# A change to a kernel

A Trainium2 kernel in raw Bass. Each change is traced through the code before it is run; then its result is given, and at the end why.

## The inputs

From the reference program:

~~~python
kernel_name = 'mk_gnn_resnorm_d1_gnn_r32_89f8e5'
_drawn_inputs = setup_inputs
def setup_inputs(seed: int=0):
    np.random.seed(seed)
    _w = jnp.asarray
    def _rec_inputs():
        import jax
        import jax.numpy as jnp
        _gk = jax.random.key(seed)
        x = -0.0002117 + 1 * jax.random.normal(jax.random.fold_in(_gk, 1), (10000, 512), jnp.float32)
        src = jax.random.randint(jax.random.fold_in(_gk, 2), (10000,), 0, 10000, jnp.int32)
        dst = jnp.minimum((10000 * jax.random.uniform(jax.random.fold_in(_gk, 3), (10000,)) ** 2.0).astype(jnp.int32), 9999)
        _o = jnp.argsort(dst, stable=True)
        src = src[_o]
        dst = dst[_o]
        return (x, src, dst)
    x, src, dst = _rec_inputs()
    def _L0_gnn_setup():
        import jax, jax.numpy as jnp
        import numpy as np
        from functools import partial
        N_NODES = 50000
        N_EDGES = 5000
        D = 512
        N_LAYERS = 8
        LN_EPS = 1e-05
        def _layer_norm(x, g, b):
            mu = jnp.mean(x, axis=-1, keepdims=True)
            var = jnp.mean(jnp.square(x - mu), axis=-1, keepdims=True)
            return (x - mu) * jax.lax.rsqrt(var + LN_EPS) * g + b
        key = jax.random.key(seed)
        ks = jax.random.split(key, 4)
        features = jax.random.normal(ks[0], (N_NODES, D), dtype=jnp.float32)
        src = jax.random.randint(ks[1], (N_EDGES,), 0, N_NODES, dtype=jnp.int64)
        dst = jax.random.randint(ks[2], (N_EDGES,), 0, N_NODES, dtype=jnp.int64)
        Ws = jax.random.normal(ks[3], (N_LAYERS, D, D), dtype=jnp.float32) * (1.0 / np.sqrt(D))
        bs = jnp.zeros((N_LAYERS, D), dtype=jnp.float32)
        ln_g = jnp.ones((N_LAYERS, D), dtype=jnp.float32)
        ln_b = jnp.zeros((N_LAYERS, D), dtype=jnp.float32)
        return {'features': features, 'src': src, 'dst': dst, 'Ws': Ws, 'bs': bs, 'ln_g': ln_g, 'ln_b': ln_b}
    _L0_gnn_all = _L0_gnn_setup()
    _L0_gnn_in = {k: v for k, v in _L0_gnn_all.items() if k in ('Ws', 'bs', 'ln_g', 'ln_b')}
    del _L0_gnn_all
    return {'x': x, 'src': src, 'dst': dst, 'L0_gnn_Ws': _L0_gnn_in['Ws'], 'L0_gnn_bs': _L0_gnn_in['bs'], 'L0_gnn_ln_g': _L0_gnn_in['ln_g'], 'L0_gnn_ln_b': _L0_gnn_in['ln_b']}
def setup_inputs(seed=0):
    import zlib
    import numpy as np
    out = dict(_drawn_inputs(seed))
    spreads = {'L0_gnn_bs': (0.0, 0.1), 'L0_gnn_ln_g': (1.0, 0.2), 'L0_gnn_ln_b': (0.0, 0.1)}
    factors = {}
    for name, (base, spread) in spreads.items():
        noise = np.random.default_rng([zlib.crc32(name.encode()), seed]).standard_normal(out[name].shape)
        drawn = base * np.exp(spread * noise) if base else spread * noise
        out[name] = jnp.asarray(drawn.astype(out[name].dtype))
    for name, factor in factors.items():
        out[name] = (out[name] * factor).astype(out[name].dtype)
    return out
~~~

## The kernel

This version passes the check below. Parts that the changes do not touch are left out, as marked.

~~~python
import concourse.bass as bass
from concourse import mybir
from contextlib import ExitStack
N = 10000
E = 10000
D = 512
LAYERS = 8
EPS = 1e-5
P = 128
KB = D // P
ET = P - 1
NE = 80
NR = 80
PADDED = NR * P
GS = 5
# ... lines 16 to 21 left out
FS = 8
LATE = 4
COLS = 8
LEVELS = 3
SETS = LEVELS + 2
NC = 2 * SETS
SLACK = 768
ROWS = PADDED + 1024
# ... lines 30 to 36 left out
CH = NE // CT
HT = 16
G = 4
LOOKUPS = LEVELS + 4
REAL = LEVELS
KEPT = {0: 0, 1: 1, 2: 2, 4: 3, 5: 4, 6: 5}
BY_SRC = (REAL, LEVELS + 2, LEVELS + 3)
VALUE_NO = (1, 2, 3, 1, 4, 5, 6)
LC = LAYERS - 1
# ... lines 46 to 52 left out
def done(n):
    return n + PRIME
# ... lines 55 to 62 left out
def build(nc, x, src, dst, dst_prev, dst_row, Ws, bs, ln_g, ln_b, out):
# ... lines 64 to 70 left out
    with ctx:
        def sb(n, s, d=f32):
            return ctx.enter_context(nc.sbuf_tensor(n, s, d))
        def sem(n):
            return ctx.enter_context(nc.semaphore(n))
        agg_t = sb("agg_t", [P, KB, PADDED])
        with nc.sbuf_tensor("dst_low_digits", [P, (NE - HT) // G, P, G], bf16) as kept_digits:
            dst_lo_a = kept_digits
# ... lines 79 to 86 stand in the diff
        s_lo = sb("s_lo", [P, 2, KB, P], f32r)
        sb("rows_made", [P, 2, D])
        co_vec_t = sb("constant_vectors", [P, D], f32r)
        sb("rows_rest", [P, UN - 7, D])
        made = [rows[:, 4, :], rows[:, 5, :]]
        gam, bet = rows[:, 8, :], rows[:, 9, :]
        with nc.sbuf_tensor("sel", [P, GS, P], f32) as selections:
            sel = selections
        sb("sel_first", [P, GS - TRIO, P])
# ... lines 96 to 102 stand in the diff
        by_tile = sb("by_tile", [P, 2, NT + AHEAD])
        wgt, rel = by_tile[:, 0, :], by_tile[:, 1, :]
        q0 = sb("q0", [1, NT], i32)
        lay_t = sb("lay_t", [1, LAYERS], i32)
# ... lines 107 to 115 stand in the diff
        ps_y = [ctx.enter_context(nc.psum_tensor(f"ps_y{i}", [P, D], f32)) for i in range(2)]
        ps_z = ctx.enter_context(nc.psum_tensor("ps_z", [P, D], f32))
        ps_l = [ps_g[:, 2 * i:2 * i + 2, :, :].rearrange("p a k n -> p (a k n)") for i in range(2)]
        ps_f = [ps_g[:, i, :, :].rearrange("p k n -> p (k n)") for i in range(GS)]
# ... lines 120 to 126 stand in the diff
            if d is not f32:
                flat = flat.bitcast(d)
            if len(shape) == 3:
# ... lines 130 to 145 left out
        def lent(home, at, shape, d=f32):
# ... lines 147 to 169 left out
        w_ring = [rows[:, 6 + n, :] for n in range(4)]
# ... lines 171 to 174 left out
        only, mixed, plain = part([NR, P]), part([NR, P]), part([NR, P])
# ... lines 176 to 179 left out
        before = part([NR, NC])
# ... lines 181 to 199 left out
        spot, Space.at = Space.at, Space.at - 2 * words([P, 2, CE], bf16)
        p_b, p_g, p_z = [part([LC, D]) for _ in range(3)]
        Space.at = spot
        Space.at = spot - 2 * words([P, 2, CE], bf16)
        v_hi = part([LC, 3, D], f32r)
        Space.at = spot
# ... lines 206 to 222 left out
        after, Space.at = Space.at, spot
# ... lines 224 to 228 left out
        after, Space.at = Space.at, spot
# ... lines 230 to 233 left out
        Space.at = spot
# ... lines 235 to 237 left out
        Space.at = over
        cls, scans = part([NR, NC, P]), part([NR, NC, P])
        spot, Space.at = Space.at, over
# ... lines 241 to 244 left out
        Space.at = spot
# ... lines 246 to 252 left out
        GX = 4
        Space.at = (GX - 1) * PADDED + (NR // GX - 1) * D
# ... lines 255 to 257 left out
        def final_rows(t, n):
            at = t // GX * D
# ... lines 260 to 266 left out
        uw_in = [sem(f"u_weights_in{k}") for k in range(4)]
# ... lines 268 to 299 left out
        fill_st = sem("row_factors_filled")
        co_in = sem("constant_factors_in")
        co_pe = sem("constant_products_done")
        co_h = sem("constant_gelu_done")
# ... lines 304 to 333 left out
        v_step = sem("vector_steps")
        p_step = sem("pool_setup_steps")
# ... lines 336 to 343 left out
        ev_ok = sem("sums_kept")
        edge_ok = sem("first_column_added")
        raw_in = [sem(f"w_chunk_in{k}") for k in range(2)]
# ... lines 347 to 372 stand in the diff
        hf_in = [sem(f"h_tile_in{k}") for k in range(FS)]
        f_sum = sem("residual_added")
        f_st = sem("final_stats")
# ... lines 376 to 382 left out
        def within(value, low, high):
            return nc.s_assert_within(value, low, high,
                                      skip_runtime_bounds_check_because="ranks and counts of N nodes and E edges bound it")
        def layer_counts(eng, L, earlier=None):
# ... lines 387 to 397 left out
        def column(eng, t, first_row):
            row = eng.value_load(q0[0:1, bass.ds(t, 1)], min_val=SLACK, max_val=ROWS)
# ... lines 400 to 406 left out
        QUADS = NR // GX
        TILES = [(t, P if t < FULL else TAIL) for t in range(FULL + 1)]
        ENDS = [1, 2, 4] + list(range(GX + GX, FULL - 2, GX)) + [FULL - 2, FULL + 1]
        GROUPS = list(zip([0] + ENDS[:-1], ENDS))
        def places(g):
            first = GROUPS[g][0] % (2 * FS)
            return slice(first, first + GROUPS[g][1] - GROUPS[g][0])
        @block.sync
        def _(sp):
# ... lines 416 to 422 stand in the diff
                sp.dma_start(w_ring[n], Ws[1, n * P:(n + 1) * P, :]).then_inc(uw_in[n], 16)
            sp.wait_ge(rows_clear, 1)
# ... lines 425 to 431 stand in the diff
              .then_inc(fill_st, 16)
            def clear(h):
                sp.dma_start(h.rearrange("(a p) n -> p a n", p=P),
                             zero_row.unsqueeze(1).to_broadcast([P, ROWS // P, D])).then_inc(h_clear, 16)
            clear(hbufs[0])
            sp.wait_ge(sc_ok, LEVELS * CH)
            sp.wait_ge(sturned, 4 * CH)
            sp.dma_start(l_b, bs[1:LAYERS, :]).then_inc(lb_in, 16)
            sp.dma_start(l_g, ln_g[1:LAYERS, :]).then_inc(lb_in, 16)
# ... lines 441 to 450 stand in the diff
            sp.wait_ge(vh_ok, 1)
            for n in (0, 3):
                kinds = min(3, KINDS - n)
                sp.dma_start(vec_d[1:LAYERS, n:n + kinds, :], v_hi[:, 0:kinds, :].bitcast(f32)).then_inc(vec_st, 16)
            sp.wait_ge(vl_ok, 1)
            for n in (0, 3):
                kinds = min(3, KINDS - n)
                sp.dma_start(vec_d[1:LAYERS, KINDS + n:KINDS + n + kinds, :], v_lo[:, 0:kinds, :].bitcast(f32)).then_inc(vec_st, 16)
# ... lines 459 to 461 left out
            sp.dma_start(abc_b, abc_d.partition_broadcast(P)).then_inc(ab_in, 16)
# ... lines 463 to 465 left out
            with sp.Fori(0, chunks) as c:
                for n, made_ok, halves in ((0, fh_ok, fac_hi), (3, fl_ok, fac_lo)):
                    sp.wait_ge(made_ok, c * 2 + 2)
                    sp.sem_inc(sp_tick, 1)
# ... lines 470 to 472 left out
            sp.sem_inc(sp_tick, 1)
            sp.sem_inc(fac_all, 1)
            sp.wait_ge(fill_st, 48)
# ... lines 476 to 478 left out
            sp.wait_ge(q0_ok, 1)
            rb = place(sp, 3, ROWS)
# ... lines 481 to 488 stand in the diff
                pairs, its, _, pb, ib, _ = counts
                base = pb * 2
                first_row = rb if L > 0 else qb
# ... lines 492 to 499 stand in the diff
                sp.dma_start(bet, ln_b[L, :].partition_broadcast(P)).then_inc(gb_in, 16)
                if L + 1 < LAYERS:
                    counts = layer_counts(sp, L + 1, counts)
                if L + 1 < LAYERS:
                    for q in range(2):
                        weights(L + 1, q)
                    with sp.Fori(0, pairs) as pair:
                        c = pair * 2
                        for k in range(2):
                            j = base + c
                            sp.wait_ge(h_ok, done(j + k + 1))
                            sp.sem_inc(sp_tick, 1)
                            sp.dma_start(hbufs[L % 2][bass.ds(within(first_row + (c + k) * P, 0, ROWS - P), P), :], made[k])\
                              .then_inc(h_st[k], 16)
# ... lines 514 to 516 left out
            def load(q):
                sp.dma_start(agg_t[:, :, bass.ds(q * D, D)],
                             x[bass.ds(q * D, D), :].rearrange("(k p) n -> p k n", p=P)).then_inc(x_in, 16)
            sp.wait_ge(lo_ok, done(base + late + 1))
            sp.sem_inc(sp_tick, 1)
            with sp.Fori(spare, QUADS - 1) as q:
                load(q)
            with sp.Fori(0, spare) as q:
                sp.wait_ge(lo_ok, done(base + q * GX + GX))
                sp.sem_inc(sp_tick, 1)
                load(q)
            sp.wait_ge(lo_ok, done(base + pairs * 2 + 2))
            sp.sem_inc(sp_tick, 1)
            at = (QUADS - 1) * D
            for k in range(FULL % GX):
                sp.dma_start(agg_t[:, k, at:at + D], x[at + k * P:at + k * P + P, :]).then_inc(x_in, 16)
# ... lines 533 to 538 left out
        def _(pool):
# ... lines 540 to 542 left out
            g.iota(ramp, pattern=[[1, P], [0, G]], base=0, channel_multiplier=0,
                   allow_small_or_imprecise_dtypes=True).then_inc(p_step, 1)
            g.memset(zero_row, 0.0).then_inc(rows_clear, 1)
            g.memset(ident_f, 0.0).then_inc(p_step, 1)
            g.memset(ones, 1.0).then_inc(p_step, 1)
            g.memset(before_p, 1.0).then_inc(p_step, 1)
            g.iota(node_i, pattern=[[1, P]], base=0, channel_multiplier=P).then_inc(p_step, 1)
            g.iota(iota_i, pattern=[[1, P]], base=0, channel_multiplier=0).then_inc(p_step, 1)
            pool.wait_ge(p_step, 6)
            g.affine_select(out=ident_f, in_=ident_f, compare_op=ALU.not_equal, fill=1.0, base=0,
                            pattern=[[-1, P]], channel_multiplier=1).then_inc(p_step, 1)
# ... lines 554 to 563 stand in the diff
            g.tensor_tensor(upto_b, before_p, ident_f, ALU.add).then_inc(p_step, 1)
            g.memset(c_cols, 0.0).then_inc(p_step, 1)
# ... lines 566 to 577 left out
            pool.wait_ge(h_st[0], 16)
# ... lines 579 to 649 left out
            for n in range(KB):
                pool.wait_ge(wh_ok, n + 1)
                g.tensor_tensor(w_lo[:, n, :], w_ring[n], w_hi[:, n, :].bitcast(f32), ALU.subtract).then_inc(w_ok, 1)
            pool.wait_ge(vh_ok, 1)
            pool.wait_ge(deg_ok, 1)
            g.tensor_tensor(v_lo, l_v, v_hi.bitcast(f32), ALU.subtract).then_inc(vl_ok, 1)
            pool.wait_ge(vec_st, 64)
            pool.wait_ge(w_ok, done(KB))
# ... lines 658 to 688 left out
            def low(j, c, k):
                pool.wait_ge(hi_ok, done(j + 1))
                pool.sem_inc(tick, 1)
# ... lines 692 to 700 stand in the diff
                base, nb = pb * 2, pairs * 2
                low(base, 0, 0)
                low(base + 1, 1, 1)
                with pool.Fori(0, pairs - 1) as pair:
                    c = pair * 2
                    for k in range(2):
                        low(base + c + k + 2, c + k + 2, k)
                        inverse(base + c + k, k)
                inverse(base + nb - 2, 0)
                inverse(base + nb - 1, 1)
            def stored(n):
                for k in range(2):
                    pool.wait_ge(h_st[k], 16 + n * 8)
                    pool.sem_inc(tick, 1)
            counts, rb = layer_counts(pool, 0), place(pool, 3, ROWS)
# ... lines 716 to 741 left out
            for q, (first, last) in enumerate(GROUPS):
                for t, n in TILES[first + FS:last + FS]:
# ... lines 744 to 746 left out
                g.tensor_tensor(f_rstd[:, own], f_var[:, own], mhalf[:, :].to_broadcast([P, own.stop - own.start]),
                                ALU.pow).then_inc(f_rs, 1)
# ... lines 749 to 755 stand in the diff
                steps[0] += 1
# ... lines 757 to 763 stand in the diff
            v.memset(sum_q, 0.0).then_inc(v_step, 1)
            v.memset(wgt[:, NE:], 0.0).then_inc(v_step, 1)
            v.memset(rel[:, NE:], 0.0).then_inc(v_step, 1)
            v.memset(row_past, 0.0).then_inc(v_step, 1)
            v.memset(outs_c, 0.0).then_inc(v_step, 1)
            steps[0] += 10
            dve.wait_ge(v_step, steps[0])
            for arrived, ends_i, n in ((h_st[1], dst_i, 2), (h_st[0], src_i, 0)):
# ... lines 772 to 777 left out
            dve.wait_ge(p_step, 1)
            for n, high, low in ((2, dst_hi, None), (0, src_hi, src_lo)):
                for c in range(NE // HT):
                    own, packs = slice(c * HT, c * HT + HT), slice(c * HT // G, (c + 1) * HT // G)
                    if n == 2:
                        kept, at = dst_low(packs.start)
# ... lines 784 to 786 left out
                    for hot, digit, digits in ((high[:, packs, :, :], n, NR), (low_c, n + 1, P)):
                        form = [P, HT // G, digits, G]
                        v.tensor_tensor(hot, ramp[:, 0:digits, :].unsqueeze(1).to_broadcast(form),
                                        packed(hilo[:, digit, own]).unsqueeze(2).to_broadcast(form), ALU.is_equal)\
                         .then_inc(hot_ok, 1)
            dve.wait_ge(prm_in, 48)
            v.bn_stats(b_stats, p_b).then_inc(v_step, 1)
# ... lines 794 to 805 stand in the diff
            steps[0] += 3
            dve.wait_ge(prev_in, 16)
            link(v.tensor_tensor(is_new, dst_i, prev_i, ALU.not_equal))
# ... lines 809 to 812 left out
            link(v.tensor_copy(ins, ps_y[1][0:NR, 0:P]))
# ... lines 814 to 940 left out
            last = KEPT[LEVELS + 1]
# ... lines 942 to 1059 left out
            first_tile, first_mixed, rb = place(dve, 0, NE), place(dve, 1, NE), place(dve, 3, ROWS)
# ... lines 1061 to 1121 left out
            with dve.Fori(0, chunks) as c:
# ... lines 1123 to 1144 left out
                for n, factor in ((1, root), (0, vari)):
                    dve.wait_ge(fh_ok, c * 2 + (2 - n))
                    dve.sem_inc(dve_tick, 1)
                    v.tensor_tensor(fac_lo[:, n, :, :], factor, fac_hi[:, n, :, :].bitcast(f32), ALU.subtract).then_inc(fl_ok, 1)
# ... lines 1149 to 1156 left out
            def zero_tail(at):
                v.tensor_copy(agg_t[:, :, bass.ds(at * P, 2 * P)],
                              zcol[:, :].unsqueeze(2).to_broadcast([P, KB, 2 * P])).then_inc(v_tail, 1)
            def sum_stage(L, its, pb, ib, nb, constants):
                base = pb * 2
                dve.wait_ge(lo_ok, done(base))
                dve.sem_inc(dve_tick, 1)
                zero_tail(nb - 2)
                v.memset(agg_t[:, :, 0:1], 0.0).then_inc(zero_ok, 1)
                if L == 0:
# ... lines 1167 to 1169 left out
                    v.tensor_copy(agg_t[:, :, bass.ds(within(rb - qb, 0, PADDED - 1), 1)], zcol[:, :].unsqueeze(2)).then_inc(zero_ok, 1)
                tile, first_row = (first_mixed, rb) if L > 0 else (first_tile, qb)
                def tiles():
                    with dve.Fori(0, its) as group:
                        t = tile_at(tile, group, UN)
                        i = ib * UN + group * UN
                        for k in range(UN):
                            r0 = column(dve, t + k, first_row)
                            select(t + k + AHEAD, k + AHEAD).then_inc(sel_ok, 1)
                            dve.wait_ge(edge_ok, done(i + k))
                            dve.sem_inc(dve_tick, 1)
                            dve.wait_ge(ev_ok, done(i + k + 1))
                            col = agg_t[:, :, bass.ds(r0, 1)]
                            v.tensor_tensor(col, ps_a[k % GS][:, :, 0:1], col, ALU.add).then_inc(edge_ok, 1)
                            if k % GS == GS - 1:
                                indices(L, t + k // GS * GS + UN, k // GS)
                def chunk(q):
                    if q == 0:
                        dve.wait_ge(y_ok, done(base))
# ... lines 1189 to 1209 stand in the diff
                select(tile + AHEAD - 1, AHEAD - 1).then_inc(sel_ok, 1)
                if L > 0:
                    dve.wait_ge(co_h, done((cb + trios) * TRIO))
                    dve.sem_inc(dve_tick, 1)
                tiles()
                if L + 1 < LAYERS:
                    dve.wait_ge(ix_ok, ib * 2 + its * 2 + (L * 2 + 2))
# ... lines 1217 to 1257 stand in the diff
                if L + 1 < LAYERS:
                    counts = layer_counts(dve, L + 1, counts)
                w_stage(L, pairs, pb)
            def add(t, n):
                dve.wait_ge(hf_in[t % FS], 16 * (t // FS + 1))
                own = final_rows(t, n)
                v.tensor_tensor(own, own, rows[0:n, t % FS, :], ALU.add).then_inc(f_sum, 1)
            def spread(t, n):
                dve.wait_ge(f_sum, t + 1)
                v.bn_stats(f_stats[0:n, t % FS, :], final_rows(t, n)).then_inc(f_st, 1)
            def mean(t, n):
                dve.wait_ge(f_st, t + 1)
                v.bn_aggr(f_mean[0:n, t % (2 * FS), :], f_stats[0:n, t % FS, :]).then_inc(f_mv, 1)
# ... lines 1271 to 1277 left out
            for t, n in TILES:
                if t < FULL:
                    add(*TILES[t + 1])
                if t > 0:
                    mean(*TILES[t - 1])
# ... lines 1283 to 1286 left out
            mean(*TILES[FULL])
            shift(len(GROUPS) - 2)
            shift(len(GROUPS) - 1)
# ... lines 1290 to 1296 stand in the diff
            for n in range(2 * CH):
                u, table = n // 2, (dst_hi_t, dst_lo_t)[n % 2]
                rows_n = (NR, P)[n % 2]
                act.wait_ge(turn_ok, n + 1)
                a.activation(table[:, u * CE:u * CE + CE], ps_l[n % 2][0:rows_n, :], ACT.Copy).then_inc(turned, 1)
# ... lines 1302 to 1304 left out
            a.activation(p_b, p_b, ACT.Gelu).then_inc(c_ok, 1)
            def copy(q):
# ... lines 1307 to 1310 left out
                a.activation(stage[:, c % 2, :], ps_l[q % 2], ACT.Copy).then_inc(lk_ev, 1)
            def turn(m):
# ... lines 1313 to 1315 left out
                a.activation(table[:, m // 2 * D:m // 2 * D + D], ps_z[0:rows_n, :], ACT.Copy).then_inc(sturned, 1)
            for q in range(LEVELS * CH):
                for m in turns(q):
                    turn(m)
# ... lines 1320 to 1325 stand in the diff
                    act.wait_ge(lb_in, 48)
                    a.activation(l_u, ps_z[0:LC, :], ACT.Copy).then_inc(u_ev, 1)
                if q == (LEVELS + 3) * CH + ROOT_AT - 1:
                    act.wait_ge(deg_ok, 1)
# ... lines 1330 to 1341 stand in the diff
            chunks = place(act, 5, RUNS)
            with act.Fori(0, chunks) as c:
                act.wait_ge(vari_ok, c + 1)
# ... lines 1345 to 1348 left out
                for n, factor in ((1, root), (0, vari)):
                    act.wait_ge(fac_ok, c * 2 + (2 - n))
                    act.sem_inc(act_tick, 1)
                    a.activation(fac_hi[:, n, :, :], factor, ACT.Copy).then_inc(fh_ok, 1)
            act.preload_act_table(ACT.Gelu)
            def hold(s, n):
                act.wait_ge(s, n)
                act.sem_inc(act_tick, 1)
            first_tile, first_mixed = place(act, 0, NE), place(act, 1, NE)
            qb, rb = place(act, 2, ROWS), place(act, 3, ROWS)
            def constant_trio(L, n, g):
                row = trio_row(rb, g)
                def store(k):
                    hold(co_h, done(n * TRIO + k + 1))
                    act.dma_start(hbufs[L % 2][bass.ds(row + k * P, P), :], co_out[:, k, :]).then_inc(co_st[k], 16)
                for k in range(TRIO):
                    hold(co_pe, n * TRIO + k + 1)
                    hold(co_st[k], n * 16 + 16)
                    a.activation(co_out[:, k, :], ps_co[k], ACT.Gelu).then_inc(co_h, 1)
# ... lines 1368 to 1373 left out
            def sum_stage(L, its, pb, ib):
# ... lines 1375 to 1378 left out
                with act.Fori(0, its) as group:
                    t = tile_at(tile, group, UN)
                    for k in range(UN):
                        i = ib * UN + group * UN
                        r0 = column(act, t + k, first_row)
                        hold(agg_ok, done(i + k + 1))
                        hold(ev_ok, done(i + k))
                        a.activation(agg_t[:, :, bass.ds(r0 + 1, P - 1)], ps_a[k % GS][:, :, 1:P], ACT.Copy)\
                         .then_inc(ev_ok, 1)
# ... lines 1388 to 1418 stand in the diff
                if L > 0:
                    constant_stage(L, trios, cb)
                sum_stage(L, its, pb, ib)
                if L + 1 < LAYERS:
                    counts = layer_counts(act, L + 1, counts)
                w_stage(L, pairs, its, pb, ib)
            def add_eps(q):
                own = places(q)
                act.wait_ge(f_mv, GROUPS[q][1])
                a.activation(f_var[:, own], f_mean[:, own, 1], ACT.Copy, bias=EPS).then_inc(f_ve, 1)
# ... lines 1429 to 1440 left out
        def _(pe):
            mm = nc.tensor.matmul
            for s in (agg_ok, y_ok, ss_mm):
                pe.sem_inc(s, PRIME)
            def dst_low_of(t):
                kept, at = dst_low(t // G)
# ... lines 1447 to 1455 left out
            def turn_dst(u):
                for k, rows_n in enumerate((NR, P)):
                    if u > 0:
                        pe.wait_ge(turned, 2 * u + k - 1)
                    for j in range(CT):
                        t = u * CT + j
                        hot = dst_low_of(t) if k else dst_hi[:, t // G, :, t % G]
                        m = mm(ps_l[k][0:rows_n, j * P:j * P + P], hot, ident_b,
                               start=True, stop=True)
                    m.then_inc(turn_ok, 1)
            def turn_src(m_no):
                hot, rows_n = ((src_hi, NR), (src_lo, P))[m_no % 2]
                if m_no > 0:
                    pe.wait_ge(sturned, m_no)
                for j in range(KB):
# ... lines 1471 to 1477 stand in the diff
            for c in range(NE // HT):
                count(c, src_hi, src_low_of, ps_z, 2 * (NE // HT))
                turn_dst(NE // HT + c)
            def look_up(q):
                n, c = divmod(q, CH)
                values = unreal_b if n == REAL else flags_b if n <= LEVELS + 1 else rank_h[:, n - LEVELS - 2, :]
# ... lines 1484 to 1521 left out
            def multiply(n):
# ... lines 1523 to 1525 left out
                at = n // KB * 8
                mm(ps_z[0:LC, :], c_cols[:, n % KB, at:at + LC], w_ring[n % 4], start=n == 0,
                   stop=n == KB * LC - 1).then_inc(u_mm, 1)
            def lookup(n, between=None):
                first = n * CH
# ... lines 1531 to 1596 left out
            mm(ps_f[3][:, 0:NE], ones_b, new_b, start=True, stop=True).then_inc(rel_ok, 1)
# ... lines 1598 to 1601 left out
            with pe.Fori(0, groups) as group:
                for h in range(2):
                    pe.wait_ge(ss_sel, group * 2 + (h + 1))
                    pe.sem_inc(pe_tick, 1)
# ... lines 1606 to 1609 left out
            mm(sums, ident_b, nothing, start=False, stop=True).then_inc(ss_done, 1)
            def constant_stage(L, pb, trios, cb):
                pe.wait_ge(t_ok, done(pb * 2))
                pe.sem_inc(pe_tick, 1)
                with pe.Fori(0, trios) as g:
                    pe.wait_ge(co_in, (cb + g) * 16 + (L + 1) * 16)
                    pe.sem_inc(pe_tick, 1)
                    for k in range(TRIO):
                        pe.wait_ge(co_h, done((cb + g) * TRIO - TRIO + k + 1))
                        pe.sem_inc(pe_tick, 1)
                        mm(ps_co[k], co_fac[:, k, :], co_vec, start=True, stop=True).then_inc(co_pe, 1)
            def sum_stage(L, its, ib):
                with pe.Fori(0, its) as group:
                    for k in range(UN):
                        i = ib * UN + group * UN
                        pe.wait_ge(sel_ok, i + (L * AHEAD + k + 1))
                        pe.sem_inc(pe_tick, 1)
                        pe.wait_ge(g_in[k], (ib + group + 1) * 16)
                        pe.sem_inc(pe_tick, 1)
                        for b in range(KB):
                            m = mm(ps_a[k % GS][:, b, :], rows[:, k, b * P:(b + 1) * P], sel[:, k % GS, :],
# ... lines 1631 to 1647 stand in the diff
                    for k in range(2):
# ... lines 1649 to 1659 stand in the diff
                        for b in range(KB):
                            m = mm(ps_y[k][:, :], s_lo[:, k, b, :], w_hi[:, b, :], start=False, stop=b == KB - 1)
                        m.then_inc(y_ok, 1)
            counts = layer_counts(pe, 0)
            for L in range(LAYERS):
# ... lines 1665 to 1693 left out
~~~

## The check

Each version is built for the chip and then run in the instruction-level simulator with its race detector on. The run must end, and the outputs must be finite and agree with the reference within bounds. A version can fail by a data race, a semaphore race, a deadlock, NaN or inf, wrong values, a read of memory that it has not written, or a refusal by the build. The simulator fills memory that was never written with NaN and refuses most reads of bytes that still belong to an earlier tile. The race detector takes semaphore waits and drains, with what follows from them, as order. Queue order serves between TensorE's matmuls and transposes, except in the row-tile case below; on another engine it does not order a compute instruction's write after an earlier compute instruction's read, whatever the distance. It also counts as data races, when nothing orders them, two engines on one PSUM bank and 32-partition quadrant, reads included; two matmuls from different row tiles of one tiling mode into one bank and quadrant; and two Pool instructions in which different Q7 cores both read or both write the same 16 partitions, the cores being counted from each operand's start partition. A wait on an engine's compute instruction covers its earlier compute instructions. Most reads of SBUF or PSUM bytes last written under another tensor's name are refused, padding included.

## Change 1, to the kernel above

~~~diff
--- before.py
+++ after.py
@@ -79,8 +79,8 @@
         w_all = sb("w_all", [P, 2, KB, D], f32r)
         w_hi, w_lo = w_all[:, 0, :, :], w_all[:, 1, :, :]
         w_raw = sb("w_raw", [P, 2, D])
-        b_rows = sb("b_rows", [P, D], f32r)
-        b_raw = w_raw
+        b_rows = sb("b_rows", [P, D])[:, :]
+        row_mean = sb("row_means", [P, LAYERS * KB])
         with nc.sbuf_tensor("rows", [P, UN, D], f32) as gathered:
             rows = gathered
         s_hi = sb("s_hi", [P, 2, KB, P], f32r)
@@ -96,7 +96,6 @@
         co_fac_t = sb("constant_factors", [P, TRIO, P], f32r)
         iota = sb("iota", [P, P])
         ones_w = sb("ones_w", [P, P], f32r)
-        negm = sb("negm", [2, 1])
         idx = sb("idx", [P, 2, NT + UN], i32)
         idx_now, idx_h = idx[:, 0, :], idx[:, 1, :]
         idx_f = idx[:, 0, 0:NR]
@@ -107,9 +106,9 @@
         at_t = sb("at_t", [1, 6], i32)
         slot = sb("slot", [P, UN + 2], i32)
         quads_t = slot[0:1, UN:UN + 2]
-        small = sb("small", [P, 25])
-        stats = small[:, 0:12].rearrange("p (a b) -> p a b", b=6)
-        mv = small[:, 12:16].rearrange("p (a b) -> p a b", b=2)
+        small = sb("small", [P, 27])
+        b_now, b_mean = small[:, 0:6], small[:, 12:14]
+        squares = small[:, 25:27]
         var, rstd, mhalf, zcol = small[:, 16:18], small[:, 18:20], small[:, 20:21], small[:, 21:25]
         ps_g = ctx.enter_context(nc.psum_tensor("ps_a", [P, GS, KB, P], f32))
         ps_a = [ps_g[:, i, :, :] for i in range(GS)]
@@ -120,7 +119,7 @@
         ps_r = [ps_f[4][:, 0:CT], ps_y[0][:, 0:CT]]
         ps_co = [ps_y[0][:, :], ps_y[1][:, :], ps_f[3]]
         co_out, co_vec, co_fac = rows[:, 7:10, :], co_vec_t[0:2 * KINDS, :], co_fac_t[0:2 * KINDS, :, :]
-        ps_t = [ps_z[:, :], ps_f[4]]
+        ps_s, ps_q, t_now = [ps_z[:, :], ps_f[4]], ps_f[0], rows[:, 7, :]
         class Space:
             at = 0
         def view(flat, shape, d):
@@ -347,26 +346,28 @@
         b_in = sem("bias_in")
         gb_in = sem("gamma_beta_in")
         w_ok = sem("w_chunk_split")
-        b_ok = sem("bias_split")
+        b_ok = sem("bias_stats_now")
+        bm_ok = sem("bias_mean_made")
+        wm_ok = sem("weight_row_means_made")
+        wc_ok = sem("first_weights_centred")
         hi_ok = sem("high_half_made")
         lo_ok = sem("low_half_made")
         y_ok = sem("product_done")
-        st_ok = sem("stats_made")
+        sq_ok = sem("squares_summed")
         sturn_ok = sem("src_one_hots_turned")
         sturned = sem("turned_src_one_hots_kept")
         act_tick = sem("act_ticks")
         dve_tick = sem("dve_ticks")
-        mv_ok = sem("mean_var_made")
+        sc_made = sem("scaled_by_gamma")
         var_ok = sem("var_eps_made")
         rs_ok = sem("rstd_made")
-        t_ok = sem("centred")
+        t_ok = sem("bias_added")
         u_ok = sem("normalised")
         h_ok = sem("gelu_done")
         h_st = [sem(f"h_stored{k}") for k in range(2)]
         pe_tick = sem("pe_ticks")
         sp_tick = sem("sp_ticks")
         wh_ok = sem("w_high_made")
-        bh_ok = sem("bias_high_made")
         v_tail = sem("tail_cleared")
         zero_ok = sem("column_cleared")
         x_in = sem("x_rows_in")
@@ -416,7 +417,6 @@
             sp.dma_start(dst_i, dst).then_inc(h_st[1], 16)
             sp.dma_start(src_i, src).then_inc(h_st[0], 16)
             sp.dma_start(prev_i, dst_prev).then_inc(prev_in, 16)
-            sp.dma_start(w_raw[0:2, 1, :], bs[0, :].partition_broadcast(2)).then_inc(b_in, 16)
             for tile, table in ((p_b, bs), (p_g, ln_g), (p_z, ln_b)):
                 sp.dma_start(tile, table[0:LC, :]).then_inc(prm_in, 16)
             for n in range(4):
@@ -425,7 +425,7 @@
             sp.wait_ge(v_step, 10)
             for n in range(2):
                 sp.dma_start(coef_d[n * 3:n * 3 + 2, :, 0:SLACK].rearrange("a l (b n) -> (a l) b n", b=2),
-                             b_rows[32:32 + 2 * LC, 0:SLACK // 2].bitcast(f32).unsqueeze(1).to_broadcast([2 * LC, 2, SLACK // 2]))\
+                             b_rows[32:32 + 2 * LC, 0:SLACK // 2].unsqueeze(1).to_broadcast([2 * LC, 2, SLACK // 2]))\
                   .then_inc(fill_st, 16)
             sp.dma_start(coef_d[2, :, :].rearrange("l (p n) -> p l n", n=P),
                          ones_w[0:(SLACK + RUNS * CR) // P, :].bitcast(f32).unsqueeze(1).to_broadcast([(SLACK + RUNS * CR) // P, LC, P]))\
@@ -441,10 +441,12 @@
             sp.dma_start(l_v[:, 2, :], ln_b[1:LAYERS, :]).then_inc(lb_in, 16)
             for n in range(4, KB * LC):
                 sp.wait_ge(u_mm, n - 3)
+                sp.wait_ge(wm_ok, n - 3)
                 sp.dma_start(w_ring[n % 4], Ws[1 + n // KB, n % KB * P:(n % KB + 1) * P, :]).then_inc(uw_in[n % 4], 16)
             sp.wait_ge(rank_ok, 1)
             sp.dma_start(rank_d, idx_f).then_inc(rank_st, 16)
             sp.wait_ge(u_mm, KB * LC)
+            sp.wait_ge(wm_ok, KB * LC)
             for n in range(KB):
                 sp.dma_start(w_ring[n], Ws[0, n * P:(n + 1) * P, :]).then_inc(w0_in, 16)
             clear(hbufs[1])
@@ -481,8 +483,6 @@
             qb = place(sp, 2, ROWS)
             def weights(L, q):
                 sp.wait_ge(w_ok, done(L * KB + q - 1))
-                if q == 0:
-                    sp.wait_ge(b_ok, done(L))
                 sp.dma_start(w_raw[:, q % 2, :], Ws[L, q * P:(q + 1) * P, :]).then_inc(raw_in[q % 2], 16)
             counts = layer_counts(sp, 0)
             for L in range(LAYERS):
@@ -492,8 +492,11 @@
                 if L > 0:
                     for q in range(2, KB):
                         weights(L, q)
-                    sp.wait_ge(w_ok, done(L * KB + KB - 1))
-                    sp.dma_start(b_raw[0:2, 0, :], bs[L, :].partition_broadcast(2)).then_inc(b_in, 16)
+                    sp.wait_ge(t_ok, done(base))
+                    sp.sem_inc(sp_tick, 1)
+                else:
+                    sp.wait_ge(wm_ok, KB * LAYERS)
+                sp.dma_start(b_rows, bs[L, :].partition_broadcast(P)).then_inc(b_in, 16)
                 sp.wait_ge(agg_ok, done(ib * UN + its * UN))
                 sp.sem_inc(sp_tick, 1)
                 sp.dma_start(gam, ln_g[L, :].partition_broadcast(P)).then_inc(gb_in, 16)
@@ -554,10 +557,7 @@
             g.affine_select(out=before_p, in_=before_p, compare_op=ALU.is_gt, fill=0.0, base=0,
                             pattern=[[1, P]], channel_multiplier=-1).then_inc(p_step, 1)
             g.memset(mhalf[:, :], -0.5).then_inc(p_step, 1)
-            g.memset(negm[:, :], -1.0).then_inc(p_step, 1)
-            pool.wait_ge(p_step, 10)
-            g.affine_select(out=negm[:, :], in_=negm[:, :], compare_op=ALU.not_equal, fill=0.0, base=0,
-                            pattern=[[0, 1]], channel_multiplier=1).then_inc(p_step, 1)
+            pool.wait_ge(p_step, 9)
             g.tensor_copy(ident_b, ident_f).then_inc(p_step, 1)
             g.tensor_copy(before_b, before_p).then_inc(p_step, 1)
             g.tensor_copy(ones_b, ones).then_inc(p_step, 1)
@@ -692,9 +692,9 @@
                 g.tensor_tensor(s_lo[:, k, :, :], agg_t[:, :, bass.ds(c * P, P)], s_hi[:, k, :, :].bitcast(f32),
                                 ALU.subtract).then_inc(lo_ok, 1)
             def inverse(j, k):
-                pool.wait_ge(mv_ok, done(j + 1))
+                pool.wait_ge(sq_ok, done(j + 1))
                 pool.sem_inc(tick, 1)
-                g.tensor_scalar(var[:, k:k + 1], mv[:, k, 1:2], EPS, None, ALU.add).then_inc(var_ok, 1)
+                g.tensor_scalar(var[:, k:k + 1], squares[:, k:k + 1], 1.0 / D, EPS, ALU.mult, ALU.add).then_inc(var_ok, 1)
                 pool.wait_ge(var_ok, done(j + 1))
                 g.tensor_tensor(rstd[:, k:k + 1], var[:, k:k + 1], mhalf[:, :], ALU.pow).then_inc(rs_ok, 1)
             def w_stage(pairs, pb):
@@ -749,7 +749,7 @@
         @block.vector
         def _(dve):
             v = nc.vector
-            for s in (w_ok, b_ok, mv_ok, t_ok, u_ok, edge_ok, st_ok):
+            for s in (w_ok, t_ok, u_ok, edge_ok, sc_made):
                 dve.sem_inc(s, PRIME)
             steps = [0]
             def link(ins):
@@ -757,7 +757,7 @@
                 ins.then_inc(v_step, 1)
                 dve.wait_ge(v_step, steps[0])
             v.memset(ones_w[:, :].bitcast(f32), 1.0).then_inc(v_step, 1)
-            v.memset(b_rows[:, :].bitcast(f32), 0.0).then_inc(v_step, 1)
+            v.memset(b_rows[:, :], 0.0).then_inc(v_step, 1)
             v.memset(zcol[:, :], 0.0).then_inc(v_step, 1)
             v.memset(idx_now[:, NE:], 0.0).then_inc(v_step, 1)
             v.memset(idx_h[:, NE:], 0.0).then_inc(v_step, 1)
@@ -794,12 +794,7 @@
             steps[0] += 1
             dve.wait_ge(v_step, steps[0])
             v.bn_aggr(b_mv, b_stats).then_inc(bst_ok, 1)
-            dve.wait_ge(b_in, 16)
-            v.tensor_copy(b_rows[0:2, :], w_raw[0:2, 1, :]).then_inc(bh_ok, 1)
-            dve.wait_ge(bh_ok, 1)
-            dve.wait_ge(p_step, 15)
-            v.scalar_tensor_tensor(b_rows[0:2, :], b_rows[0:2, :].bitcast(f32), negm[:, :], w_raw[0:2, 1, :],
-                                   ALU.mult, ALU.add).then_inc(b_ok, 1)
+            dve.wait_ge(p_step, 13)
             v.tensor_copy(iota[:, :], iota_i).then_inc(v_step, 1)
             v.memset(ones_r, 1.0).then_inc(v_step, 1)
             v.tensor_scalar(valid, node_i, float(N), None, ALU.is_lt).then_inc(v_step, 1)
@@ -1189,21 +1184,14 @@
                         dve.sem_inc(dve_tick, 1)
                     dve.wait_ge(raw_in[q % 2], (L * 2 + q // 2 - 1) * 16)
                     dve.sem_inc(dve_tick, 1)
-                    v.tensor_copy(w_hi[:, q, :], w_raw[:, q % 2, :]).then_inc(wh_ok, 1)
+                    mean = row_mean[:, L * KB + q:L * KB + q + 1]
+                    v.tensor_scalar(w_hi[:, q, :], w_raw[:, q % 2, :], mean, None, ALU.add).then_inc(wh_ok, 1)
                     dve.wait_ge(wh_ok, L * KB + q + 1)
-                    v.tensor_tensor(w_lo[:, q, :], w_raw[:, q % 2, :], w_hi[:, q, :].bitcast(f32), ALU.subtract)\
-                     .then_inc(w_ok, 1)
-                def bias():
-                    dve.wait_ge(b_in, (L + 1) * 16)
-                    dve.sem_inc(dve_tick, 1)
-                    v.tensor_copy(b_rows[0:2, :], b_raw[0:2, 0, :]).then_inc(bh_ok, 1)
-                    dve.wait_ge(bh_ok, L + 1)
-                    v.scalar_tensor_tensor(b_rows[0:2, :], b_rows[0:2, :].bitcast(f32), negm[:, :], b_raw[0:2, 0, :],
-                                           ALU.mult, ALU.add).then_inc(b_ok, 1)
+                    v.scalar_tensor_tensor(w_lo[:, q, :], w_raw[:, q % 2, :], mean, w_hi[:, q, :].bitcast(f32),
+                                           ALU.add, ALU.subtract).then_inc(w_ok, 1)
                 if L > 0:
                     for q in range(KB):
                         chunk(q)
-                    bias()
                     trios, cb = constants
                     dve.wait_ge(co_pe, (cb + trios) * TRIO)
                     dve.sem_inc(dve_tick, 1)
@@ -1217,41 +1205,55 @@
                     dve.wait_ge(sel_ok, ib * UN + its * UN + (L + 1) * AHEAD)
                     dve.sem_inc(dve_tick, 1)
                     first_tiles(L + 1)
-            def centre(j, k):
+            def bias(L):
+                dve.wait_ge(b_in, (L + 1) * 16)
+                dve.sem_inc(dve_tick, 1)
+                v.bn_stats(b_now, b_rows).then_inc(b_ok, 1)
+                dve.wait_ge(b_ok, L + 1)
+                v.bn_aggr(b_mean, b_now).then_inc(bm_ok, 1)
+                dve.wait_ge(bm_ok, L + 1)
+            def add_bias(j, k):
+                dve.wait_ge(sc_made, done(j))
+                dve.sem_inc(dve_tick, 1)
+                dve.wait_ge(sq_ok, done(j))
+                dve.sem_inc(dve_tick, 1)
                 dve.wait_ge(y_ok, done(j + 1))
-                v.bn_stats(stats[:, k, :], ps_y[k][:, :]).then_inc(st_ok, 1)
-                dve.wait_ge(st_ok, done(j + 1))
+                v.scalar_tensor_tensor(t_now, ps_y[k][:, :], b_mean[:, 0:1], b_rows,
+                                       ALU.subtract, ALU.add).then_inc(t_ok, 1)
+            def by_gamma(j, k):
+                dve.wait_ge(t_ok, done(j + 1))
+                v.tensor_tensor(ps_s[k], t_now, gam, ALU.mult).then_inc(sc_made, 1)
+            def scale(j, j_pair, k):
+                dve.wait_ge(sc_made, done(j + 1))
                 dve.sem_inc(dve_tick, 1)
-                v.bn_aggr(mv[:, k, :], stats[:, k, :]).then_inc(mv_ok, 1)
-                dve.wait_ge(h_ok, done(j - 1))
-                dve.wait_ge(mv_ok, done(j + 1))
-                dve.sem_inc(dve_tick, 1)
-                v.scalar_tensor_tensor(ps_t[k], ps_y[k][:, :], mv[:, k, 0:1], gam,
-                                       ALU.subtract, ALU.mult).then_inc(t_ok, 1)
-            def scale(j, k):
-                dve.wait_ge(t_ok, done(j + 1))
+                dve.wait_ge(h_st[k], j_pair * 8 + 16)
                 dve.sem_inc(dve_tick, 1)
                 dve.wait_ge(rs_ok, done(j + 1))
-                v.scalar_tensor_tensor(ps_t[k], ps_t[k], rstd[:, k:k + 1], bet,
+                v.scalar_tensor_tensor(made[k], ps_s[k], rstd[:, k:k + 1], bet,
                                        ALU.mult, ALU.add).then_inc(u_ok, 1)
             def w_stage(L, pairs, pb):
                 base, nb = pb * 2, pairs * 2
+                bias(L)
                 dve.wait_ge(gb_in, (L + 1) * 32)
                 dve.sem_inc(dve_tick, 1)
-                centre(base, 0)
+                add_bias(base, 0)
+                by_gamma(base, 0)
                 with dve.Fori(0, pairs - 1) as pair:
                     j = base + pair * 2
                     for k in range(2):
-                        centre(j + k + 1, 1 - k)
-                        scale(j + k, k)
-                scale(base + nb - 2, 0)
-                centre(base + nb - 1, 1)
-                scale(base + nb - 1, 1)
+                        add_bias(j + k + 1, 1 - k)
+                        scale(j + k, j, k)
+                        by_gamma(j + k + 1, 1 - k)
+                add_bias(base + nb - 1, 1)
+                scale(base + nb - 2, base + nb - 2, 0)
+                by_gamma(base + nb - 1, 1)
+                scale(base + nb - 1, base + nb - 2, 1)
             first_tiles(0)
             counts = layer_counts(dve, 0)
             dve.wait_ge(fl_ok, chunks * 2)
             dve.sem_inc(dve_tick, 1)
             dve.wait_ge(h_clear, 32)
+            dve.wait_ge(wm_ok, KB * LAYERS)
             for L in range(LAYERS):
                 pairs, its, trios, pb, ib, cb = counts
                 sum_stage(L, its, pb, ib, pairs * 2, (trios, cb))
@@ -1290,7 +1292,7 @@
         @block.scalar
         def _(act):
             a = nc.scalar
-            for s in (ev_ok, hi_ok, h_ok, co_h):
+            for s in (ev_ok, hi_ok, h_ok, co_h, sq_ok):
                 act.sem_inc(s, PRIME)
             for k in range(TRIO):
                 act.sem_inc(co_st[k], 16)
@@ -1320,6 +1322,18 @@
             act.wait_ge(ct_ok, 1)
             a.activation(c_cols.rearrange("p k (l n) -> p k l n", n=9)[:, :, :, 0],
                          ps_z[:, 0:KB * LC].rearrange("p (k l) -> p k l", l=LC), ACT.Copy).then_inc(cz_ok, 1)
+            def mean_of(n):
+                a.activation(b_rows, w_ring[n % 4], ACT.Copy, scale=-1.0 / D,
+                             accum_out=row_mean[:, n:n + 1]).then_inc(wm_ok, 1)
+            def later_means(first, last):
+                for n in range(first, last):
+                    if n == 0:
+                        act.wait_ge(fill_st, 48)
+                    else:
+                        act.wait_ge(wm_ok, n)
+                    act.wait_ge(uw_in[n % 4], 16 * (n // 4 + 1))
+                    mean_of(KB + n)
+            later_means(0, CH)
             for q in range((LEVELS + 1) * CH, LOOKUPS * CH):
                 if q == (LEVELS + 2) * CH:
                     act.wait_ge(u_mm, KB * LC)
@@ -1330,12 +1344,22 @@
                     a.activation(root_e, deg_e, ACT.Sqrt).then_inc(root_ok, 1)
                 if not straight(q):
                     copy(q)
+                if (LEVELS + 1) * CH < q < (LEVELS + 2) * CH:
+                    at = CH + 2 * (q - (LEVELS + 1) * CH - 1)
+                    later_means(at, at + 2)
             act.wait_ge(rd_ok, LOOKUPS * CH)
             act.wait_ge(ug_ok, 2)
             act.wait_ge(lb_in, 48)
             a.activation(v_hi, l_v, ACT.Copy).then_inc(vh_ok, 1)
             act.wait_ge(w0_in, 16 * KB)
             for n in range(KB):
+                act.wait_ge(wm_ok, KB * LC + n)
+                mean_of(n)
+            for n in range(KB):
+                act.wait_ge(wm_ok, KB * LC + n + 1)
+                a.activation(w_ring[n], w_ring[n], ACT.Identity, bias=row_mean[:, n:n + 1]).then_inc(wc_ok, 1)
+            for n in range(KB):
+                act.wait_ge(wc_ok, n + 1)
                 a.activation(w_hi[:, n, :], w_ring[n], ACT.Copy).then_inc(wh_ok, 1)
             act.wait_ge(lay_ok, 1)
             act.wait_ge(q0_ok, 1)
@@ -1388,31 +1412,38 @@
             def high(j, c, k):
                 hold(y_ok, done(j - 1))
                 a.activation(s_hi[:, k, :, :], agg_t[:, :, bass.ds(c * P, P)], ACT.Copy).then_inc(hi_ok, 1)
-            def gelu(j, j_pair, k, last, at):
+            def square(j, k):
+                hold(t_ok, done(j + 1))
+                hold(sq_ok, done(j))
+                a.activation(ps_q, t_now, ACT.Square, accum_out=squares[:, k:k + 1]).then_inc(sq_ok, 1)
+            def gelu(j, k, last, at):
                 hold(u_ok, done(j + 1))
-                hold(h_st[k], j_pair * 8 + 16)
-                a.activation(made[k], ps_t[k], ACT.Gelu).then_inc(h_ok, 1)
+                a.activation(made[k], made[k], ACT.Gelu).then_inc(h_ok, 1)
                 if last:
                     hold(h_ok, done(j + 1))
                     act.dma_start(hbufs[(LAYERS - 1) % 2][at, :], made[k]).then_inc(h_st[k], 16)
             def w_stage(L, pairs, its, pb, ib):
                 base, nb = pb * 2, pairs * 2
-                hold(b_ok, done(L + 1))
                 hold(y_ok, done(base - 1))
                 hold(ev_ok, done(ib * UN + its * UN))
                 hold(edge_ok, done(ib * UN + its * UN))
                 for n in range(3):
                     high(base + n, n, n % 2)
+                square(base, 0)
+                def row(n):
+                    return bass.ds(within(rb + n * P, 0, ROWS - P), P)
                 with act.Fori(0, pairs - 2) as pair:
                     c = pair * 2
                     for k in range(2):
                         j = base + c
                         high(j + k + 3, c + k + 3, 1 - k)
-                        gelu(j + k, j, k, L + 1 == LAYERS, bass.ds(within(rb + (c + k) * P, 0, ROWS - P), P))
+                        square(j + k + 1, 1 - k)
+                        gelu(j + k, k, L + 1 == LAYERS, row(c + k))
                 high(base + nb - 1, nb - 1, 1)
                 for n in range(4, 0, -1):
-                    gelu(base + nb - n, base + nb - n - n % 2, n % 2, L + 1 == LAYERS,
-                         bass.ds(within(rb + (nb - n) * P, 0, ROWS - P), P))
+                    if n > 1:
+                        square(base + nb - n + 1, (n + 1) % 2)
+                    gelu(base + nb - n, n % 2, L + 1 == LAYERS, row(nb - n))
             counts = layer_counts(act, 0)
             for L in range(LAYERS):
                 pairs, its, trios, pb, ib, cb = counts
@@ -1471,7 +1502,7 @@
                     m = mm(ps_z[0:rows_n, j * P:j * P + P], hot[:, m_no // 2, :, j], ident_b,
                            start=True, stop=True)
                 m.then_inc(sturn_ok, 1)
-            pe.wait_ge(p_step, 15)
+            pe.wait_ge(p_step, 13)
             for c in range(NE // HT):
                 count(c, dst_hi, dst_low_of, ps_y[1], 0)
                 turn_dst(c)
@@ -1631,17 +1662,15 @@
                                    start=True, stop=True)
                         m.then_inc(agg_ok, 1)
             def bridge(L, pb):
-                pe.wait_ge(b_ok, done(L + 1))
+                pe.wait_ge(w_ok, done(L * KB + KB))
                 pe.sem_inc(pe_tick, 1)
                 pe.wait_ge(t_ok, done(pb * 2 - 1))
                 pe.sem_inc(pe_tick, 1)
                 for _ in range(BRIDGE):
-                    mm(ps_y[0][:, :], ones_w[:, :], b_rows[:, :], start=True, stop=True)
+                    mm(ps_y[0][:, :], ones_w[:, :], w_hi[:, 0, :], start=True, stop=True)
             def w_stage(L, pairs, pb):
                 base = pb * 2
                 pe.wait_ge(w_ok, done(L * KB + KB))
-                pe.sem_inc(pe_tick, 1)
-                pe.wait_ge(b_ok, done(L + 1))
                 pe.sem_inc(pe_tick, 1)
                 with pe.Fori(0, pairs) as pair:
                     c = pair * 2
@@ -1649,11 +1678,10 @@
                         j = base + c
                         pe.wait_ge(t_ok, done(j + k - 1))
                         pe.sem_inc(pe_tick, 1)
-                        mm(ps_y[k][:, :], ones_w[:, :], b_rows[:, :], start=True, stop=False)
                         pe.wait_ge(hi_ok, done(j + k + 1))
                         pe.sem_inc(pe_tick, 1)
                         for b in range(KB):
-                            mm(ps_y[k][:, :], s_hi[:, k, b, :], w_hi[:, b, :], start=False, stop=False)
+                            mm(ps_y[k][:, :], s_hi[:, k, b, :], w_hi[:, b, :], start=b == 0, stop=False)
                             mm(ps_y[k][:, :], s_hi[:, k, b, :], w_lo[:, b, :], start=False, stop=False)
                         pe.wait_ge(lo_ok, done(j + k + 1))
                         pe.sem_inc(pe_tick, 1)
~~~

### Trace

1. Hunks in order.
 - Names: `b_rows` becomes plain f32 and `b_raw` goes. `row_means` [P,32] is new and `negm` goes. `small` grows to 27 columns with `b_now`, `b_mean`, `squares`. `ps_t` becomes `ps_s` (`ps_z`, `ps_f[4]`), with `ps_q` = `ps_f[0]` and `t_now` = `rows[:, 7, :]`.
 - Semaphores: `bm_ok`, `wm_ok`, `wc_ok`, `sq_ok`, `sc_made` in; `st_ok`, `mv_ok`, `bh_ok` out.
 - SP: bias broadcast to 128 partitions per layer; ring loads also wait `wm_ok`; the `b_ok` wait goes.
 - Pool: two `p_step` increments fewer; `inverse` reads `squares`.
 - DVE: weights centred in `chunk`; `centre`/`scale` become `add_bias`/`by_gamma`/`scale`.
 - ACT: row means, centring of layer 0, `square`, in-place gelu.
 - PE: the bias matmul goes, `start=b == 0`, and the bridge reads `w_hi`.

2. Arithmetic. `mean_of` accumulates `scale=-1.0 / D` times a weight row, so `row_mean` holds minus the mean. `chunk` adds it, and layer 0 adds it through `Identity` with a bias. The product is then centred, and `add_bias` gives (y − mean b) + b, also centred. The variance is `squares * 1.0 / D + EPS`. Then t·gamma·rstd + beta follows. The values are those of the layer norm.

3. Setup counts. Pool reached 10 `p_step` at `negm`; now `mhalf` is the ninth, and the wait is 9. `ident_b`, `before_b`, `ones_b`, `upto_b` bring it to 13, where 15 stood before. The waits of 13 in DVE and PE match.

4. Is `b_rows` overwritten while its zeros still fill `coef_d`? `later_means` waits `fill_st` 48 at n = 0; the fills give 16·3 = 48. The memset is before them through `v_step` 10. Each later mean waits `wm_ok` n, ordering the writes of `b_rows`. SP loads the layer 0 bias after `wm_ok` 32 = 28 + 4. For L > 0 it waits `t_ok` done(base), so every earlier reader has finished.

5. Means and the ring. `ps_l` has 1024 columns and `turn_dst` fills CT blocks of 128, so CT = 8 and CH = 10. `later_means(0, 10)` runs first, then q = 41..49 gives at = 10, 12, ..., 26: means 0..27, all 28. Load n waits `u_mm` n−3 and `wm_ok` n−3, so slot n%4 is free of both readers. At n = 4 both waits are 1. Mean n waits `uw_in` 16·(n//4+1), and load n+4 cannot start before mean n ends, so one increment set meets the wait.

6. Can ACT stall there? Mean 9 needs load 9, hence `u_mm` 6, from PE's `multiply`, whose interleaving lies in left-out lines. If PE can issue six products before it needs ACT's next copy, this proceeds; nothing printed shows otherwise. This stays an open risk.

7. Layer 0 weights. SP waits `wm_ok` 28 and `u_mm` 28 before reloading the ring. ACT waits `w0_in`, takes means 0..3, centres in place after `wm_ok`, and splits after `wc_ok`. Pool's `w_lo` waits `wh_ok`, so it reads the centred ring.

8. Later weights. `row_mean[:, L * KB + q]` was written by `mean_of(KB + n)` with n = (L−1)·4+q, and DVE waits `wm_ok` 32 before the layers. `w_raw` is no longer shared with a bias, so the dropped `b_ok` wait guarded nothing left. `weights(L, q)` still waits `w_ok`, whose increment follows both reads.

9. `t_now` is a single buffer. `add_bias(j)` waits `sc_made` done(j) and `sq_ok` done(j), so both readers of tile j−1 have finished. `by_gamma` and `square` wait `t_ok` done(j+1). Row 7 is also `co_out[:, 0]` and a gather row. ACT's next constant stage follows its last gelu, whose `u_ok` follows `by_gamma`; next-layer gathers need stored rows through `h_st`. In this layer, PE's reads of row 7 reach DVE through `agg_ok`, `ev_ok` and the waits in `tiles`.

10. Does `by_gamma(j+1)` overwrite `ps_s` before `scale(j-1)` has read it? Queue order on DVE does not suffice. Yet `add_bias(j+1)` waits `sc_made` done(j+1), the completion of `by_gamma(j)`, issued after `scale(j-1)`; that wait covers it.

11. `squares[:, k]` and `rstd[:, k]`: `square(j)` follows `t_ok` of j, issued after `scale(j-2)`, which waited `rs_ok`. Pool's read of `squares` for j−2 is therefore over, and pool's write of `rstd` for j comes after `scale(j-2)` through `sq_ok`.

12. `made[k]`: `scale` waits `h_st[k]` ≥ j_pair·8+16. With p pairs stored the semaphore has 16+16p and j_pair = 2p, so the count is exact. The gelu is in place after `u_ok`, and the store follows `h_ok`.

13. PSUM. The Trainium skill's PSUM page says two engines must stay off one bank and quadrant at once, reads included. ACT's `ps_q` is bank 0 of `ps_g`, held behind `ev_ok` and `edge_ok`; DVE's `ps_f[4]` and `ps_z` are other banks. PE's next write to bank 0 needs gathers of stored rows. `square` precedes `scale` through `sq_ok` and `rs_ok`, so it precedes those stores. `ps_y[k]` is released by `t_ok`, now raised by its only reader. The first matmul of the group has `start`, as the PSUM page requires.

14. Deadlock in the pipeline, base 0. DVE: add 0, gamma 0, add 1, scale 0, gamma 1, add 2. ACT: high 0–2, square 0, high 3, square 1, gelu 0. Add 1 needs square 0; scale 0 needs `inverse(0)`, which follows `low` of 2 and so only y 0. Add 2 needs square 1, issued before gelu 0. High 3 needs y 1, which needs `t_ok` done(0), high 1 and `low` of 1. For nb = 80 the tail is square 77, gelu 76, square 78, gelu 77, square 79, gelu 78, gelu 79. DVE's tail, add 79, scale 78, gamma 79, scale 79, fits: gelu 77 comes from the loop, and add 79 needs square 78, issued after gelu 76.

15. Bridge. It waits `w_ok` and reads `w_hi[:, 0, :]`; the next rewrite waits `y_ok` done(base) from later PE work. Its target `ps_y[0]` is behind `t_ok` done(2pb−1).

16. Operands and space. Each new DVE instruction takes at most one PSUM input and writes 4-byte PSUM elements; Pool touches SBUF only. SBUF grows by 128 + 8 − 4 bytes per partition before padding; NT is left out, so the total cannot be formed.

17. Forecast: the riskiest new access is the reuse of `t_now` and `ps_s`, closed by `dve.wait_ge(sc_made, done(j))` and its `sq_ok` partner. The remaining doubts, a setup stall or space, rest on unseen lines. The version is expected to pass.

Verdict before the run: it passes the check (chance of passing: 77 in 100).

### Result

The version passed the check. It also gave the right result on a Trainium2 chip.

## Why change 1 passed

A near version failed with a data race:

~~~text
PsumBankConflict: PSUM bank conflict (core 0): Activation READ(ps_z) and the earlier DVE READ(ps_z) both use PSUM bank 7, partitions 0-31, and nothing orders them: the earlier instruction is DVE instruction #562 and engine Activation is only synchronized with DVE instructions through #561.
Prior Instruction I-5927 : DVE TensorTensor wait:S[bias_added]>=9 out=[dt.float32@ps_a_set+512:[[2560, 128], [1, 512]]] in=[dt.float32@ps_z_set:[[512, 128], [1, 512]], dt.float32@rows_set+4096:[[5120, 128], [1, 512]]] op=AluOpType.mult  update:S[scaled_by_gamma]++1
[cut]
~~~

From that version to this one:

~~~diff
--- before.py
+++ after.py
@@ -120,5 +120,5 @@
         ps_co = [ps_y[0][:, :], ps_y[1][:, :], ps_f[3]]
         co_out, co_vec, co_fac = rows[:, 7:10, :], co_vec_t[0:2 * KINDS, :], co_fac_t[0:2 * KINDS, :, :]
-        ps_t, ps_s, ps_q = [ps_z[:, :], ps_f[4]], [ps_f[1], ps_f[2]], ps_f[0]
+        ps_s, ps_q, t_now = [ps_z[:, :], ps_f[4]], ps_f[0], rows[:, 7, :]
         class Space:
             at = 0
@@ -1214,12 +1214,14 @@
                 dve.wait_ge(bm_ok, L + 1)
             def add_bias(j, k):
-                dve.wait_ge(u_ok, done(j - 1))
+                dve.wait_ge(sc_made, done(j))
+                dve.sem_inc(dve_tick, 1)
+                dve.wait_ge(sq_ok, done(j))
                 dve.sem_inc(dve_tick, 1)
                 dve.wait_ge(y_ok, done(j + 1))
-                v.scalar_tensor_tensor(ps_t[k], ps_y[k][:, :], b_mean[:, 0:1], b_rows,
+                v.scalar_tensor_tensor(t_now, ps_y[k][:, :], b_mean[:, 0:1], b_rows,
                                        ALU.subtract, ALU.add).then_inc(t_ok, 1)
             def by_gamma(j, k):
                 dve.wait_ge(t_ok, done(j + 1))
-                v.tensor_tensor(ps_s[k], ps_t[k], gam, ALU.mult).then_inc(sc_made, 1)
+                v.tensor_tensor(ps_s[k], t_now, gam, ALU.mult).then_inc(sc_made, 1)
             def scale(j, j_pair, k):
                 dve.wait_ge(sc_made, done(j + 1))
@@ -1414,5 +1416,5 @@
                 hold(t_ok, done(j + 1))
                 hold(sq_ok, done(j))
-                a.activation(ps_q, ps_t[k], ACT.Square, accum_out=squares[:, k:k + 1]).then_inc(sq_ok, 1)
+                a.activation(ps_q, t_now, ACT.Square, accum_out=squares[:, k:k + 1]).then_inc(sq_ok, 1)
             def gelu(j, k, last, at):
                 hold(u_ok, done(j + 1))
~~~

It could most easily have broken at the two readers of the bias-added tile. `by_gamma` on DVE and `square` on ACT both start from `t_ok` done(j + 1), and nothing orders one after the other.

In the near version that tile was `ps_t[k]`, in PSUM. The message names the pair: DVE's TensorTensor reads `ps_z`, waiting on `bias_added`, and an Activation reads `ps_z`. Both are in bank 7, and Activation is synchronized only through DVE #561, which is likely the `add_bias` before #562. Two engines reading one bank and quadrant conflict when nothing orders them. The check states this, and the Trainium skill's PSUM page reports reads against reads raising the error on the chip.

Here `t_now = rows[:, 7, :]` is SBUF, where the bank rule does not apply, so two concurrent reads are harmless. In PSUM, ACT's `ps_q` is `ps_f[0]`, while `ps_s` is `ps_z` and `ps_f[4]`, which only DVE uses in this stage.

Moving to one SBUF row costs double buffering. `dve.wait_ge(sc_made, done(j))` and `dve.wait_ge(sq_ok, done(j))` pay for that: `add_bias(j)` starts only after both readers of tile j − 1 are done. A version without those waits was not run.

The trace in hindsight. The forecast was right. Step 9 decided it, with step 13 for the banks: both readers of `t_now` finish before it is rewritten. No step says that `by_gamma` and `square` read `t_now` unordered, and that its place in SBUF is what makes this legal; that is the line the near version shows.

Step 14 is false where it says "gelu 77 comes from the loop". With nb = 80 the loop makes 38 trips and its last gelu is 75; gelu 77 stands in the tail, as the same step lists. Scale 78 needs gelu 76 and scale 79 needs gelu 77, so the order still closes.

Steps 6, 9 (gathers), 13 (gathers) and 16 rested on left-out lines; the pass settles the setup stall and the space.

To carry over. When a change gives one tile readers on two engines that wait on the same semaphore value, check whether the tile is in PSUM, since unordered reads of one bank and quadrant conflict. If it is moved to a single SBUF buffer, check that the next write waits for both readers.
